# A change to a kernel

A Trainium2 kernel in raw Bass. Each change is traced through the code before it is run; then its result is given, and at the end why.

## The inputs

The reference program's inputs, by name, type and shape:

~~~text
x: float32 [8, 128, 512]
ctx_4096: float32 [8, 128, 512]
mask_BxSxS2_bk0: bool [8, 128, 128]
g_xattn: float32 [1]
g_ffn: float32 [1]
L0_xattn_position_bias: float32 [32, 128, 128]
L0_xattn_ln_weight: float32 [512]
L0_xattn_w_q: float32 [4096, 512]
L0_xattn_w_k: float32 [4096, 512]
L0_xattn_w_v: float32 [4096, 512]
L0_xattn_w_out: float32 [512, 4096]
L0_ffn_base_W: float32 [512, 512]
L0_ffn_base_b: float32 [512]
L0_ffn_router_W: float32 [15, 512]
L0_ffn_router_b: float32 [15]
L0_ffn_A: float32 [8, 16, 512]
L0_ffn_B: float32 [8, 512, 16]
L0_ffn_expert_map: int32 [15]
~~~

## The kernel

This version passes the check below. Parts that the changes do not touch are left out, as marked.

~~~python
from contextlib import ExitStack
import concourse.bass as bass
from concourse import mybir
F32 = mybir.dt.float32
F32R = mybir.dt.float32r
U8 = mybir.dt.uint8
I32 = mybir.dt.int32
ALU = mybir.AluOpType
ACT = mybir.ActivationFunctionType
AX = mybir.AxisListType
P = 128
B, S, D = 8, 128, 512
H, DH = 32, 128
DC = D // P
HALVES = 2
BH = B // HALVES
TH = BH * S
G = H // 2
UNITS = 4 * G
NR, E, R = 15, 8, 16
ER = E * R
RW = ER + 16
LN_EPS = 1e-5
RMS_EPS = 1e-5
LORA_SCALE = 2.0
MASKED = 2.0 ** 100
def build(nc, x, ctxT, mask, g_xattn, g_ffn, bias, lnw, wqk, wv, wo, baseT, base_b, loraR, router_b,
          lora_B, expert_map, out):
    with ExitStack() as ctx:
        def sb(name, shape, dt=F32):
            return ctx.enter_context(nc.sbuf_tensor(name, shape, dt))
        def psum(name, shape):
            return ctx.enter_context(nc.psum_tensor(name, shape, F32))
        def sem(name):
            return ctx.enter_context(nc.semaphore(name))
# ... lines 36 to 66 left out
        tgate = sb("tgate", [P, 2])
        half_neg = sb("half_neg", [P, BH])
        bn6 = sb("bn6", [P, 2, BH, 6])
        mv = sb("mv", [P, 2, BH, 2])
        rstd_in, rstd = sb("rstd_in", [P, 2, BH]), sb("rstd", [P, 2, BH])
        rms_in, rms_r = sb("rms_in", [P, 2, BH]), sb("rms_r", [P, 2, BH])
        negmean = sb("negmean", [P, 2, BH])
# ... lines 74 to 91 left out
        QP = psum("QP", [P, TH])
# ... lines 93 to 123 left out
        q_hi_done, k_hi_done, p_hi_done, a_hi_done = (sem(n) for n in (
            "q_hi_done", "k_hi_done", "p_hi_done", "a_hi_done"))
        q_lo_done, k_lo_done, p_lo_done, a_lo_done = (sem(n) for n in (
            "q_lo_done", "k_lo_done", "p_lo_done", "a_lo_done"))
        small_s_done, small_a_done, exp_done = sem("small_s_done"), sem("small_a_done"), sem("exp_done")
        bm_done, bms_done, a_rest_done = sem("bm_done"), sem("bms_done"), sem("a_rest_done")
# ... lines 130 to 133 left out
        f_w_hi, f_w_lo = sem("f_w_hi"), sem("f_w_lo")
        f_u, f_x1, f_bn, f_mv = sem("f_u"), sem("f_x1"), sem("f_bn"), sem("f_mv")
        f_stat, f_rstd, f_y = sem("f_stat"), sem("f_rstd"), sem("f_y")
        f_yt, f_yhi, f_ylo = sem("f_yt"), sem("f_yhi"), sem("f_ylo")
        f_rl, f_lg, f_chain, f_exp = sem("f_rl"), sem("f_lg"), sem("f_chain"), sem("f_exp")
# ... lines 139 to 141 left out
        def reached(eng, s, n):
            if not isinstance(n, int) or n > 0:
                eng.wait_ge(s, n)
        def f32(ap):
            return ap.bitcast(F32)
        def rows(half):
            return slice(half * TH, (half + 1) * TH)
        def tok(j):
            return slice(j * S, (j + 1) * S)
        def out_tiles_before(u, half, p):
            return 2 * (u - p) - 4
        w_base_hi = qk_hi.ap().rearrange("p a b c d -> p (a b c d)").rearrange("p (c n) -> p c n", c=DC)
        w_base_lo = qk_lo.ap().rearrange("p a b c d -> p (a b c d)").rearrange("p (c n) -> p c n", c=DC)
# ... lines 155 to 161 left out
        RL = [Vb.ap().rearrange("p a b -> p (a b)")[:, 0:2 * RW].rearrange("p (i n) -> p i n", i=2),
# ... lines 163 to 175 left out
        def _(sp):
# ... lines 177 to 182 left out
            sp.dma_start(qk_raw[:, 0, :, :, :], wqk[0, :, :, :, :]).then_inc(ld_qk[0], 16)
            sp.dma_start(row_bc[:, :], lnw.broadcast_to([P, D])).then_inc(ld_lnw, 16)
            sp.dma_start(qk_raw[:, 1, :, :, :], wqk[1, :, :, :, :]).then_inc(ld_qk[1], 16)
            sp.dma_start(bias_sb[:, 0, :], bias[0, :, :]).then_inc(ld_bias[0], 16)
            sp.dma_start(acc[:, BH:B, :], x[:, BH:B, :]).then_inc(ld_x[BH], 16)
            sp.wait_ge(c_lo_done, DC)
            sp.dma_start(stage[:, :, :], ctxT[:, :, rows(1)]).then_inc(ld_c[DC], 16)
            sp.dma_start(bias_sb[:, 1, :], bias[1, :, :]).then_inc(ld_bias[1], 16)
            sp.dma_start(o_raw[:, :, :], wo[0, :, :, :]).then_inc(ld_o, 16)
            sp.dma_start(gate[:, 0:1], g_xattn.broadcast_to([P, 1])).then_inc(ld_gate, 16)
            sp.dma_start(gate[:, 1:2], g_ffn.broadcast_to([P, 1])).then_inc(ld_gate, 16)
            sp.dma_start(rb_bc[:, :], router_b.broadcast_to([P, NR])).then_inc(ld_small, 16)
            sp.dma_start(emap[:, :], expert_map.broadcast_to([P, NR])).then_inc(ld_small, 16)
            def next_group(g):
                sp.wait_ge(qk_lo_done, 2 * g + 1)
                sp.dma_start(qk_raw[:, 0, :, :, :], wqk[2 * g + 2, :, :, :, :]).then_inc(ld_qk[0], 16)
                sp.wait_ge(wv_lo_done, g + 1)
                sp.dma_start(v_raw[:, :, :], wv[g + 1, :, :, :]).then_inc(ld_wv, 16)
                sp.wait_ge(qk_lo_done, 2 * g + 2)
                sp.dma_start(qk_raw[:, 1, :, :, :], wqk[2 * g + 3, :, :, :, :]).then_inc(ld_qk[1], 16)
                sp.wait_ge(bm_done, 4 * g + 3)
                sp.dma_start(bias_sb[:, 0, :], bias[2 * g + 2, :, :]).then_inc(ld_bias[0], 16)
                sp.wait_ge(bm_done, 4 * g + 4)
                sp.dma_start(bias_sb[:, 1, :], bias[2 * g + 3, :, :]).then_inc(ld_bias[1], 16)
                sp.wait_ge(wo_lo_done, g + 1)
                sp.dma_start(o_raw[:, :, :], wo[g + 1, :, :, :]).then_inc(ld_o, 16)
            next_group(0)
            sp.wait_ge(xn_done, B)
            sp.dma_start(row_bc[:, :], base_b.broadcast_to([P, D])).then_inc(ld_bb, 16)
            sp.wait_ge(c_lo_done, 2 * DC)
            sp.dma_start(stage[:, :, :], baseT).then_inc(ld_base, 16)
            with sp.Fori(1, G - 1) as g:
                next_group(g)
            sp.wait_ge(wv_lo_done, G)
            sp.dma_start(v_raw[:, :, 0:RW], loraR).then_inc(ld_lora, 16)
            sp.wait_ge(qk_lo_done, 2 * G)
            sp.dma_start(x_again, x[:, 0:BH, :]).then_inc(ld_x2[0], 16)
            sp.wait_ge(wo_lo_done, G)
            sp.dma_start(o_raw[:, 0, :], lora_B).then_inc(ld_loraB, 16)
            sp.wait_ge(f_u, BH)
            sp.dma_start(x_again, x[:, BH:B, :]).then_inc(ld_x2[1], 16)
            for j in range(B):
                sp.wait_ge(f_out, j + 1)
                sp.dma_start(out[:, j, :], out_ring[j % 2]).then_inc(stored[j % 2], 16)
            for done in stored:
                sp.wait_ge(done, 16 * (B // 2))
        @block.gpsimd
        def _(pool):
            pool.memset(ident[:, :], 0.0).then_inc(ident_zero, 1)
            pool.memset(half_neg[:, :], -0.5).then_inc(consts_done, 1)
            pool.iota(eidx[:, :], pattern=[[1, E]], base=0, channel_multiplier=0).then_inc(consts_done, 1)
            pool.wait_ge(ident_zero, 1)
            pool.affine_select(out=ident[:, :], in_=ident[:, :], compare_op=ALU.not_equal, fill=1.0,
                               base=0, pattern=[[-1, P]], channel_multiplier=1).then_inc(ident_done, 1)
            pool.wait_ge(consts_done, 2)
            def split_qk_lo(n, p):
                pool.wait_ge(qk_hi_done, n + 1)
                pool.tensor_tensor(qk_lo[:, p, :, :, :], qk_raw[:, p, :, :, :], f32(qk_hi[:, p, :, :, :]),
                                   ALU.subtract).then_inc(qk_lo_done, 1)
            def split_wv_lo(g):
                pool.wait_ge(wv_hi_done, g + 1)
                pool.tensor_tensor(v_lo[:, :, :], v_raw[:, :, :], f32(v_hi[:, :, :]),
                                   ALU.subtract).then_inc(wv_lo_done, 1)
            def root(h):
                pool.wait_ge(stats_done, 3 * h + 1)
                pool.tensor_tensor(rstd[:, h, :], rstd_in[:, h, :], half_neg[:, :], ALU.pow).then_inc(rstd_done, 1)
                pool.wait_ge(stats_done, 3 * h + 3)
                pool.tensor_tensor(rms_r[:, h, :], rms_in[:, h, :], half_neg[:, :], ALU.pow).then_inc(rms_done, 1)
            def bias_and_mask(g, s):
                t, p, half = 4 * g + s, s % 2, s // 2
                reached(pool, bms_done, t)
                if s < 2:
                    pool.wait_ge(ld_bias[p], 16 * (g + 1))
                if isinstance(g, int) and t == 0:
                    pool.wait_ge(mask_done, 1)
                one = bias_sb[:, p, :].rearrange("p (a k) -> p a k", a=1)
                pool.tensor_tensor(bm[:, :, :], maskneg[:, half * BH:(half + 1) * BH, :],
                                   one.broadcast_to([P, BH, S]), ALU.add).then_inc(bm_done, 1)
            def step(g, s):
                t, first = 4 * g + s, isinstance(g, int) and g == 0
                if not (first and t < 1):
                    reached(pool, s_done, t - 1)
                    pool.wait_ge(small_s_done, t)
                    pool.wait_ge(bm_done, t)
                    pool.tensor_tensor(bms[:, :, :], bm[:, :, :], small_s[:, :, :], ALU.add).then_inc(bms_done, 1)
                if not (first and t < 2):
                    a_remainder(t - 2, ((s - 2) % 4) // 2, s % 2)
                if s == 3 and not (isinstance(g, int) and g == G - 1):
                    split_qk_lo(2 * g + 2, 0)
                if s == 0 and not first:
                    split_qk_lo(2 * g + 1, 1)
                bias_and_mask(g, s)
                if s == 2 and not (isinstance(g, int) and g == G - 1):
                    split_wv_lo(g + 1)
            def a_remainder(u, half, p):
                reached(pool, a_lo_done, u)
                pool.wait_ge(small_a_done, u + 1)
                pool.wait_ge(a_hi_done, u + 1)
                pool.tensor_tensor(a_rest[:, :], small_a[:, :], f32(A_hi[:, half, p, :]),
                                   ALU.subtract).then_inc(a_rest_done, 1)
            def context_lo(c):
                pool.wait_ge(c_hi_done, DC + c + 1)
                pool.tensor_tensor(cT_lo[:, c, rows(1)], stage[:, c, :], f32(cT_hi[:, c, rows(1)]),
                                   ALU.subtract).then_inc(c_lo_done, 1)
            split_wv_lo(0)
            root(0)
            split_qk_lo(0, 0)
            split_qk_lo(1, 1)
            step(0, 0)
            context_lo(0)
            root(1)
            for c in range(1, DC):
                context_lo(c)
            for s in range(1, 4):
                step(0, s)
            with pool.Fori(1, G - 1) as g:
                for s in range(4):
                    step(g, s)
            for s in range(4):
                step(G - 1, s)
            def bms_last():
                reached(pool, s_done, UNITS - 1)
                pool.wait_ge(small_s_done, UNITS)
                pool.wait_ge(bm_done, UNITS)
                pool.tensor_tensor(bms[:, :, :], bm[:, :, :], small_s[:, :, :], ALU.add).then_inc(bms_done, 1)
            def late_low(n, dst, src, hi):
                pool.wait_ge(f_w_hi, n + 1)
                pool.tensor_tensor(dst, src, f32(hi), ALU.subtract).then_inc(f_w_lo, 1)
            def late_root(h):
                pool.wait_ge(f_stat, h + 1)
                pool.tensor_tensor(rstd[:, h, :], rstd_in[:, h, :], half_neg[:, :], ALU.pow).then_inc(f_rstd, 1)
            late_low(0, v_lo[:, :, 0:RW], v_raw[:, :, 0:RW], v_hi[:, :, 0:RW])
            late_low(1, w_base_lo[:, 0:2, :], stage[:, 0:2, :], w_base_hi[:, 0:2, :])
            late_root(0)
            bms_last()
            a_remainder(UNITS - 2, 1, 0)
            late_low(2, w_base_lo[:, 2:4, :], stage[:, 2:4, :], w_base_hi[:, 2:4, :])
            late_low(3, w_loraB_lo, o_raw[:, 0, :], w_loraB_hi)
            a_remainder(UNITS - 1, 1, 1)
            pool.wait_ge(f_tb, 1)
            for j in range(B):
                if j == 2:
                    late_root(1)
                pool.wait_ge(f_x1, j + 1)
                reached(pool, f_out, j - 1)
                if j < 2:
                    pool.wait_ge(exp_done, UNITS)
                    pool.wait_ge(bms_done, UNITS)
                pool.tensor_tensor(x1b[j % 2], acc[:, j, :], row_bc[:, :], ALU.add).then_inc(f_x1b, 1)
        @block.scalar
        def _(act):
            def high(dst, src, done):
                act.activation(dst, src, ACT.Copy).then_inc(done, 1)
            def context_hi(h, c):
                act.wait_ge(ld_c[c if h == 0 else DC], 16)
                high(cT_hi[:, c, rows(h)], stage[:, c, :], c_hi_done)
            def centred(j):
                h, i = j // BH, j % BH
                act.wait_ge(mean_done, h + 1)
                act.activation(acc[:, j, :], acc[:, j, :], ACT.Identity,
                               bias=negmean[:, h, i:i + 1]).then_inc(centred_done, 1)
            def hidden(j):
                h, i = j // BH, j % BH
                act.wait_ge(rstd_done, h + 1)
                act.wait_ge(xn_done, j + 1)
                act.activation(acc[:, j, :], acc[:, j, :], ACT.Identity,
                               scale=rstd[:, h, i:i + 1]).then_inc(hidden_done, 1)
            def x_hi(j):
                act.wait_ge(xt_psum, j + 1)
                high(xT_hi[:, :, tok(j)], xT_bank[j].rearrange("p (c n) -> p c n", c=DC), x_hi_done)
            def split_qk_hi(g, p):
                act.wait_ge(ld_qk[p], 16 * (g + 1))
                reached(act, k_done, 4 * g - 1 + p)
                high(qk_hi[:, p, :, :, :], qk_raw[:, p, :, :, :], qk_hi_done)
            def split_wv_hi(g):
                act.wait_ge(ld_wv, 16 * (g + 1))
                reached(act, v_done, 4 * g)
                high(v_hi[:, :, :], v_raw[:, :, :], wv_hi_done)
            def split_wo_hi(g):
                act.wait_ge(ld_o, 16 * (g + 1))
                reached(act, o_done, 8 * g)
                high(o_hi[:, :, :], o_raw[:, :, :], wo_hi_done)
            def small_scores(u):
                act.wait_ge(scores_done, u + 1)
                reached(act, bms_done, u)
                act.activation(small_s[:, :, :], Sb[:, :, 1, :], ACT.Copy).then_inc(small_s_done, 1)
            def attention_hi(u, half, p):
                act.wait_ge(pv_done, u + 1)
                reached(act, o_done, out_tiles_before(u, half, p))
                high(A_hi[:, half, p, :].rearrange("p (b q) -> p b q", b=BH), Ab[:, :, 0, :], a_hi_done)
                reached(act, a_rest_done, u)
                act.activation(small_a[:, :].rearrange("p (b q) -> p b q", b=BH), Ab[:, :, 1, :],
                               ACT.Copy).then_inc(small_a_done, 1)
            def exponentials(u):
                act.wait_ge(max_done, u + 1)
                reached(act, norm_done, u)
                for i in range(BH):
                    last = act.activation(p_exp[:, i, :], s_sb[:, i, :], ACT.Exp, bias=negmax[:, i:i + 1],
                                          accum_out=rowsum[:, i:i + 1])
                last.then_inc(exp_done, 1)
            def probs_hi(u):
                act.wait_ge(pt_done, u + 1)
                reached(act, pv_done, u)
                high(P_hl[:, :, 0, :], QP[:, :].rearrange("p (b q) -> p b q", b=BH), p_hi_done)
            def v_piece_hi(v, i):
                act.wait_ge(v_done, v + 1)
                if i == 0:
                    reached(act, pv_done, v - 2)
                if i == 2:
                    reached(act, pv_done, v - 2)
                bank = V_bank1 if isinstance(v, int) and v == 1 else Vb[:, :, :]
                high(V_hi[:, 2 * i:2 * i + 2, :], bank, v_hi_done)
            def q_hi(t):
                act.wait_ge(q_done, t + 1)
                reached(act, scores_done, t)
                high(Q_hi[:, :], QP[:, :], q_hi_done)
            def k_hi(t):
                act.wait_ge(k_done, t + 1)
                reached(act, scores_done, t)
                high(K_hl[:, :, 0, :], Kb[:, :].rearrange("p (b k) -> p b k", b=BH), k_hi_done)
            def step(g, s):
                t = 4 * g + s
                first, last = (isinstance(g, int) and g == n for n in (0, G - 1))
                small_scores(t - 1)
                if first and s == 1:
                    q_hi(t)
                    for j in range(BH, B):
                        x_hi(j)
                    exponentials(t - 1)
                else:
                    attention_hi(t - 2, ((s - 2) % 4) // 2, s % 2)
                    exponentials(t - 1)
                    q_hi(t)
                if last and s == 3:
                    feed_forward_hi(0)
                    feed_forward_hi(1)
                k_hi(t)
                if first and s < 3:
                    hidden(BH + 2 * s - 2)
                    hidden(BH + 2 * s - 1)
                if s == 3 and not last:
                    split_qk_hi(g + 1, 0)
                if s == 0:
                    split_qk_hi(g, 1)
                probs_hi(t - 1)
                if not (last and s == 3):
                    v_piece_hi(t + 1, (s + 1) % 4)
                if s == 2:
                    if not last:
                        split_wv_hi(g + 1)
                    split_wo_hi(g)
            def feed_forward_hi(n):
                if n == 0:
                    act.wait_ge(ld_lora, 16)
                    act.wait_ge(v_done, UNITS)
                    high(v_hi[:, :, 0:RW], v_raw[:, :, 0:RW], f_w_hi)
                elif n == 1:
                    act.wait_ge(ld_base, 16)
                    act.wait_ge(k_done, UNITS - 1)
                    high(w_base_hi[:, 0:2, :], stage[:, 0:2, :], f_w_hi)
                elif n == 2:
                    act.wait_ge(k_done, UNITS)
                    high(w_base_hi[:, 2:4, :], stage[:, 2:4, :], f_w_hi)
                else:
                    act.wait_ge(ld_loraB, 16)
                    act.wait_ge(pv_done, UNITS - 2)
                    high(w_loraB_hi, o_raw[:, 0, :], f_w_hi)
            split_wv_hi(0)
            for c in range(DC):
                context_hi(0, c)
            centred(0)
            split_qk_hi(0, 0)
# ... lines 455 to 473 left out
                step(0, s)
                if s == 1:
                    act.wait_ge(ld_gate, 32)
                    act.activation(tgate[:, :], gate[:, :], ACT.Tanh).then_inc(tanh_done, 1)
            with act.Fori(1, G - 1) as g:
                for s in range(4):
                    step(g, s)
            for s in range(4):
                step(G - 1, s)
            def y_hi(j):
                act.wait_ge(f_yt, j + 1)
                high(xT_hi[:, :, tok(j)], yT_bank[j % 2].rearrange("p (c n) -> p c n", c=DC), f_yhi)
            def route_exp(h):
                act.wait_ge(f_lg, h + 1)
                act.activation(le[:, :, :], lg[:, :, :], ACT.Exp).then_inc(f_exp, 1)
            def hw_hi(h):
                act.wait_ge(f_hwt, h + 1)
                reached(act, f_base, BH * h)
                high(hwT_hi[:, :], Kb[:, :], f_hwhi)
            small_scores(UNITS - 1)
            y_hi(0)
            y_hi(1)
            attention_hi(UNITS - 2, 1, 0)
            y_hi(2)
            exponentials(UNITS - 1)
            y_hi(3)
            feed_forward_hi(2)
            feed_forward_hi(3)
            probs_hi(UNITS - 1)
            route_exp(0)
            attention_hi(UNITS - 1, 1, 1)
            hw_hi(0)
            for j in range(BH, B):
                y_hi(j)
            route_exp(1)
            hw_hi(1)
        @block.vector
        def _(dve):
            def low(dst, src, hi, done):
                dve.tensor_tensor(dst, src, f32(hi), ALU.subtract).then_inc(done, 1)
            def context_lo(c):
                dve.wait_ge(c_hi_done, c + 1)
                low(cT_lo[:, c, rows(0)], stage[:, c, :], cT_hi[:, c, rows(0)], c_lo_done)
            def layernorm_stats(h):
                for i in range(BH):
                    dve.wait_ge(ld_x[i if h == 0 else BH], 16)
                    dve.bn_stats(bn6[:, h, i, :], acc[:, BH * h + i, :]).then_inc(bn_done, 1)
                for i in range(BH):
                    dve.wait_ge(bn_done, 2 * BH * h + i + 1)
                    dve.bn_aggr(mv[:, h, i, :], bn6[:, h, i, :]).then_inc(bn_done, 1)
                dve.wait_ge(bn_done, 2 * BH * (h + 1))
                dve.tensor_scalar(rstd_in[:, h, :], mv[:, h, :, 1], LN_EPS, None, ALU.add).then_inc(stats_done, 1)
                dve.tensor_scalar(negmean[:, h, :], mv[:, h, :, 0], -1.0, None, ALU.mult).then_inc(mean_done, 1)
            def rms_stats(h):
                dve.wait_ge(rstd_done, h + 1)
                dve.tensor_tensor(rms_in[:, h, :], mv[:, h, :, 1], rstd[:, h, :], ALU.mult).then_inc(ms_done, 1)
                dve.wait_ge(ms_done, h + 1)
                dve.tensor_tensor(rms_in[:, h, :], rms_in[:, h, :], rstd[:, h, :], ALU.mult).then_inc(stats_done, 1)
                dve.wait_ge(stats_done, 3 * h + 2)
                dve.tensor_scalar(rms_in[:, h, :], rms_in[:, h, :], RMS_EPS, None, ALU.add).then_inc(stats_done, 1)
            def norm_scales(h):
                dve.wait_ge(rms_done, h + 1)
                dve.tensor_tensor(norm_scale[:, h, :], rstd[:, h, :], rms_r[:, h, :], ALU.mult).then_inc(scale_done, 1)
            def normed(j):
                h, i = j // BH, j % BH
                if j == 0:
                    dve.wait_ge(ld_lnw, 16)
                if i == 0:
                    dve.wait_ge(scale_done, h + 1)
                dve.wait_ge(centred_done, j + 1)
                if j >= BH:
                    dve.wait_ge(xt_psum, j - BH + 1)
                dve.scalar_tensor_tensor(out=xn_at[j % BH], in0=acc[:, j, :], scalar=norm_scale[:, h, i:i + 1],
                                         in1=row_bc[:, :], op0=ALU.mult, op1=ALU.mult).then_inc(xn_done, 1)
            def x_lo(j):
                dve.wait_ge(x_hi_done, j + 1)
                low(xT_lo[:, :, tok(j)], xT_bank[j].rearrange("p (c n) -> p c n", c=DC),
                    xT_hi[:, :, tok(j)], x_lo_done)
            def mask_valid():
                dve.wait_ge(ld_mask, 16)
                dve.tensor_reduce(valid[:, :], mask8, AX.X, ALU.max).then_inc(valid_done, 1)
            def mask_negative():
                dve.tensor_scalar(maskneg[:, :, :], mask8, 1.0, MASKED, ALU.subtract, ALU.mult).then_inc(mask_done, 1)
            def scores(u):
                reached(dve, exp_done, u)
                dve.wait_ge(bms_done, u + 1)
                dve.tensor_tensor(s_sb[:, :, :], Sb[:, :, 0, :], bms[:, :, :], ALU.add).then_inc(s_done, 1)
                dve.wait_ge(s_done, u + 1)
                dve.tensor_reduce(negmax[:, :], s_sb[:, :, :], AX.X, ALU.max, negate=True).then_inc(max_done, 1)
            def attention_lo(u, half, p):
                dve.wait_ge(a_rest_done, u + 1)
                dve.tensor_tensor(A_lo[:, half, p, :].rearrange("p (b q) -> p b q", b=BH), Ab[:, :, 0, :],
                                  a_rest[:, :].rearrange("p (b q) -> p b q", b=BH), ALU.add).then_inc(a_lo_done, 1)
            def normalise(u, half):
                dve.wait_ge(exp_done, u + 1)
                dve.reciprocal(rinv[:, :], rowsum[:, :]).then_inc(rinv_done, 1)
                dve.wait_ge(rinv_done, u + 1)
                dve.tensor_tensor(rscale[:, :], rinv[:, :], valid[:, half * BH:(half + 1) * BH],
                                  ALU.mult).then_inc(rscale_done, 1)
                dve.wait_ge(rscale_done, u + 1)
                reached(dve, pt_done, u)
                scale = rscale[:, :].rearrange("p (b o) -> p b o", o=1).broadcast_to([P, BH, S])
                dve.tensor_tensor(p_norm[:, :, :], p_exp[:, :, :], scale, ALU.mult).then_inc(norm_done, 1)
            def probs_lo(u):
                dve.wait_ge(p_hi_done, u + 1)
                low(P_hl[:, :, 1, :], QP[:, :].rearrange("p (b q) -> p b q", b=BH), P_hl[:, :, 0, :], p_lo_done)
            def v_piece_lo(v, i):
                dve.wait_ge(v_hi_done, v + 1)
                bank = V_bank1 if isinstance(v, int) and v == 1 else Vb[:, :, :]
                low(V_lo[:, 2 * i:2 * i + 2, :], bank, V_hi[:, 2 * i:2 * i + 2, :], v_lo_done)
            def add_out(n, j):
                dve.wait_ge(o_done, n + 1)
                dve.tensor_tensor(acc[:, j, :], Ob[:, :], acc[:, j, :], ALU.add).then_inc(acc_done, 1)
            def q_lo(t):
                dve.wait_ge(q_hi_done, t + 1)
                low(Q_lo[:, :], QP[:, :], Q_hi[:, :], q_lo_done)
            def k_lo(t):
                dve.wait_ge(k_hi_done, t + 1)
                low(K_hl[:, :, 1, :], Kb[:, :].rearrange("p (b k) -> p b k", b=BH), K_hl[:, :, 0, :], k_lo_done)
            def split_wo_lo(g):
                dve.wait_ge(wo_hi_done, g + 1)
                low(o_lo[:, :, :], o_raw[:, :, :], o_hi[:, :, :], wo_lo_done)
            def step(g, s):
                t = 4 * g + s
                first, last = (isinstance(g, int) and g == n for n in (0, G - 1))
                if first and s == 3:
                    dve.wait_ge(hidden_done, B)
                if s == 3:
                    split_wo_lo(g)
                if first and s == 1:
                    x_lo(4)
                    dve.wait_ge(xt_psum, 7)
                scores(t - 1)
                if not (first and t < 2):
                    attention_lo(t - 2, ((s - 2) % 4) // 2, s % 2)
                if first and s == 1:
                    q_lo(t)
                    x_lo(5)
                    x_lo(6)
                    x_lo(7)
                normalise(t - 1, ((s - 1) % 4) // 2)
                if not (first and s == 1):
                    q_lo(t)
                if last and s == 3:
                    return
                k_lo(t)
                o, j = t - 3, 2 * ((s - 3) % 4)
                if not (first and t < 3):
                    add_out(2 * o, j)
                probs_lo(t - 1)
                v_piece_lo(t + 1, (s + 1) % 4)
                if not (first and t < 3):
                    add_out(2 * o + 1, j + 1)
            chained = [0]
            def tick(ins):
                chained[0] += 1
                ins.then_inc(f_chain, 1)
                dve.wait_ge(f_chain, chained[0])
            def x_plus_gated(j):
                dve.wait_ge(acc_done, 2 * UNITS - 2 * B + j + 1)
                if j % BH == 0:
                    dve.wait_ge(ld_x2[j // BH], 16)
                    dve.wait_ge(tanh_done, 1)
                dve.scalar_tensor_tensor(out=acc[:, j, :], in0=acc[:, j, :], scalar=tgate[:, 0:1],
                                         in1=x_again[:, j % BH, :], op0=ALU.mult, op1=ALU.add).then_inc(f_u, 1)
            def x1(j):
                n = 2 * UNITS - B + j
                dve.wait_ge(o_done, n + 1)
                dve.wait_ge(f_u, j + 1)
                dve.scalar_tensor_tensor(out=acc[:, j, :], in0=late_bank[n], scalar=tgate[:, 0:1],
                                         in1=acc[:, j, :], op0=ALU.mult, op1=ALU.add).then_inc(f_x1, 1)
            def x1_spread(j):
                dve.wait_ge(f_x1, j + 1)
                dve.bn_stats(bn6[:, j // BH, j % BH, :], acc[:, j, :]).then_inc(f_bn, 1)
            def x1_stats(j):
                dve.wait_ge(f_bn, j + 1)
                dve.bn_aggr(mv[:, j // BH, j % BH, :], bn6[:, j // BH, j % BH, :]).then_inc(f_mv, 1)
            def half_x1(h):
                for i in range(BH + 2):
                    if i < BH:
                        x1(BH * h + i)
                    if 0 < i <= BH:
                        x1_spread(BH * h + i - 1)
                    if i > 1:
                        x1_stats(BH * h + i - 2)
                ffn_rstd_in(h)
            def ffn_rstd_in(h):
                dve.wait_ge(f_mv, BH * (h + 1))
                dve.tensor_scalar(rstd_in[:, h, :], mv[:, h, :, 1], LN_EPS, None, ALU.add).then_inc(f_stat, 1)
            def y(j):
                h, i = j // BH, j % BH
                if i == 0:
                    dve.wait_ge(f_rstd, h + 1)
                if j == 0:
                    dve.wait_ge(f_w_lo, 1)
                reached(dve, f_yt, j - 1)
                dve.tensor_scalar(y_ring[j % 2], acc[:, j, :], mv[:, h, i, 0:1], rstd[:, h, i:i + 1],
                                  ALU.subtract, ALU.mult).then_inc(f_y, 1)
            def y_lo(j):
                dve.wait_ge(f_yhi, j + 1)
                low(xT_lo[:, :, tok(j)], yT_bank[j % 2].rearrange("p (c n) -> p c n", c=DC),
                    xT_hi[:, :, tok(j)], f_ylo)
            def router_constants():
                dve.wait_ge(ld_small, 32)
                dve.wait_ge(consts_done, 2)
                tick(dve.tensor_copy(emap_f[:, :], emap[:, :]))
                tick(dve.tensor_copy(eidx_f[:, :], eidx[:, :]))
                for e in range(E):
                    ins = dve.tensor_scalar(onehot[:, e, :], emap_f[:, :], eidx_f[:, e:e + 1], LORA_SCALE,
                                            ALU.is_equal, ALU.mult)
                tick(ins)
                dve.wait_ge(ld_bb, 16)
                dve.wait_ge(tanh_done, 1)
                dve.tensor_scalar(row_bc[:, :], row_bc[:, :], tgate[:, 1:2], None, ALU.mult).then_inc(f_tb, 1)
            def route(h):
                for k in range(2):
                    dve.wait_ge(f_rl, 2 * h + k + 1)
                    bc = rb_bc[:, :].rearrange("p (a n) -> p a n", a=1).broadcast_to([P, 2, NR])
                    tick(dve.tensor_tensor(lg[:, 2 * k:2 * k + 2, :], RL[k][:, :, ER:ER + NR], bc, ALU.add))
                tick(dve.tensor_reduce(lmax[:, :], lg[:, :, :], AX.X, ALU.max))
                top = lmax[:, :].rearrange("p (b o) -> p b o", o=1).broadcast_to([P, BH, NR])
                dve.tensor_tensor(lg[:, :, :], lg[:, :, :], top, ALU.subtract).then_inc(f_lg, 1)
                dve.wait_ge(f_exp, h + 1)
                tick(dve.tensor_reduce(lsum[:, :], le[:, :, :], AX.X, ALU.add))
                tick(dve.reciprocal(lrec[:, :], lsum[:, :]))
                inv = lrec[:, :].rearrange("p (b o) -> p b o", o=1).broadcast_to([P, BH, NR])
                tick(dve.tensor_tensor(probs[:, :, :], le[:, :, :], inv, ALU.mult))
                for i in range(BH):
                    ins = dve.max(top8[:, i, :], probs[:, i, :])
                tick(ins)
                for i in range(BH):
                    ins = dve.match_replace(rest[:, i, :], top8[:, i, :], probs[:, i, :], 0.0)
                tick(ins)
                tick(dve.tensor_tensor(chosen[:, :, :], probs[:, :, :], rest[:, :, :], ALU.subtract))
                sel = chosen[:, :, :].rearrange("p i (a n) -> p i a n", a=1).broadcast_to([P, BH, E, NR])
                one = onehot[:, :, :].rearrange("p (a e) n -> p a e n", a=1).broadcast_to([P, BH, E, NR])
                tick(dve.tensor_tensor(picked[:, :, :, :], sel, one, ALU.mult))
                tick(dve.tensor_reduce(we[:, :, :], picked[:, :, :, :], AX.X, ALU.add))
                reached(dve, f_hwt, h)
                dve.wait_ge(pt_done, UNITS)
# ... lines 714 to 718 left out
            def hw_lo(h):
                dve.wait_ge(f_hwhi, h + 1)
                low(hwT_lo[:, :], Kb[:, :], hwT_hi[:, :], f_hwlo)
            def result(j):
                dve.wait_ge(f_base, j + 1)
                dve.wait_ge(f_x1b, j + 1)
                reached(dve, stored[j % 2], 16 * (j // 2))
                dve.scalar_tensor_tensor(out=out_ring[j % 2], in0=base_bank[j % BH], scalar=tgate[:, 1:2],
                                         in1=x1b[j % 2], op0=ALU.mult, op1=ALU.add).then_inc(f_out, 1)
            for c in range(DC):
                context_lo(c)
            layernorm_stats(0)
            mask_valid()
            rms_stats(0)
            mask_negative()
            norm_scales(0)
            v_piece_lo(0, 0)
            for j in range(BH):
                normed(j)
            v_piece_lo(1, 1)
            for j in range(BH):
                x_lo(j)
            layernorm_stats(1)
            k_lo(0)
            q_lo(0)
            rms_stats(1)
            norm_scales(1)
            for j in range(BH, B):
                normed(j)
            for s in range(1, 4):
                step(0, s)
            router_constants()
            with dve.Fori(1, G - 1) as g:
                for s in range(4):
                    step(g, s)
            for s in range(4):
                step(G - 1, s)
                if s == 1:
                    for j in range(BH):
                        x_plus_gated(j)
            half_x1(0)
            k_lo(UNITS - 1)
            probs_lo(UNITS - 2)
            y(0)
            y(1)
            y_lo(0)
            y(2)
            y_lo(1)
            y(3)
            scores(UNITS - 1)
            y_lo(2)
            attention_lo(UNITS - 2, 1, 0)
            y_lo(3)
            normalise(UNITS - 1, 1)
            for j in range(BH, B):
                x_plus_gated(j)
            probs_lo(UNITS - 1)
            route(0)
            attention_lo(UNITS - 1, 1, 1)
            hw_lo(0)
            half_x1(1)
            result(0)
            y(4)
            result(1)
            y(5)
            y_lo(4)
            y(6)
            y_lo(5)
            y(7)
            y_lo(6)
            y_lo(7)
            result(2)
            result(3)
            route(1)
            hw_lo(1)
            for j in range(BH, B):
                result(j)
        @block.tensor
        def _(pe):
            def product(dst, w_hi, w_lo, m_hi, m_lo, start, stop):
                pe.matmul(dst, w_lo, m_hi, start=start, stop=False)
                pe.matmul(dst, w_hi, m_lo, start=False, stop=False)
                return pe.matmul(dst, w_hi, m_hi, start=False, stop=stop)
            def x_transpose(j):
                pe.wait_ge(xn_done, j + 1)
                if j >= BH:
                    pe.wait_ge(x_lo_done, 5 if j == 7 else j - BH + 1)
                for c in range(DC):
                    last = pe.transpose(xT_bank[j][:, c * P:(c + 1) * P], xn_at[j % BH][:, c * P:(c + 1) * P],
                                        ident[:, :])
                last.then_inc(xt_psum, 1)
            def project(bank, p, which, source_hi, source_lo, half, done):
                for c in range(DC):
                    last = product(bank, qk_hi[:, p, which, c, :], qk_lo[:, p, which, c, :],
                                   source_hi[:, c, rows(half)], source_lo[:, c, rows(half)], c == 0, c == DC - 1)
                last.then_inc(done, 1)
            def v_piece(v, g, i):
                in_other = isinstance(v, int) and v == 1
                if not in_other:
                    reached(pe, v_lo_done, v)
                bank = V_bank1 if in_other else Vb[:, :, :]
                if i == 0:
                    pe.wait_ge(wv_lo_done, g + 1)
                for k in range(2):
                    j = 2 * i + k
                    for c in range(DC):
                        last = product(bank[:, k, :], cT_hi[:, c, tok(j)], cT_lo[:, c, tok(j)],
                                       v_hi[:, c, :], v_lo[:, c, :], c == 0, c == DC - 1)
                last.then_inc(v_done, 1)
            def out_tile(n, g, j):
                bank = late_bank.get(n, Ob[:, :]) if isinstance(n, int) else Ob[:, :]
                if isinstance(n, int) and n > 2 * UNITS - B:
                    reached(pe, f_x1, n - 1 - (2 * UNITS - B))
                else:
                    reached(pe, acc_done, n)
                half, b = j // BH, j % BH
                if j == 0:
                    pe.wait_ge(wo_lo_done, g + 1)
                if j % BH == 0:
                    pe.wait_ge(a_lo_done, 4 * g + 2 * half + 2)
                for p in range(2):
                    last = product(bank, A_hi[:, half, p, tok(b)], A_lo[:, half, p, tok(b)],
                                   o_hi[:, p, :], o_lo[:, p, :], p == 0, p == 1)
                last.then_inc(o_done, 1)
            def transpose_probs(u):
                pe.wait_ge(norm_done, u + 1)
                for b in range(BH):
                    last = pe.transpose(QP[:, tok(b)], p_norm[:, b, :], ident[:, :])
                last.then_inc(pt_done, 1)
            def scores(u):
                pe.wait_ge(q_lo_done, u + 1)
                pe.wait_ge(k_lo_done, u + 1)
                reached(pe, s_done, u)
                reached(pe, small_s_done, u)
                for b in range(BH):
                    pe.matmul(Sb[:, b, :, :], Q_hi[:, tok(b)], K_hl[:, b, :, :], start=True, stop=False)
                    last = pe.matmul(Sb[:, b, 0, :], Q_lo[:, tok(b)], K_hl[:, b, 0, :], start=False, stop=True)
                last.then_inc(scores_done, 1)
            def apply_probs(u, half, p, v_pieces):
                pe.wait_ge(p_lo_done, u + 1)
                pe.wait_ge(v_lo_done, v_pieces)
                reached(pe, a_lo_done, u)
                reached(pe, small_a_done, u)
                for b in range(BH):
                    j, cols = BH * half + b, slice(p * DH, (p + 1) * DH)
                    pe.matmul(Ab[:, b, :, :], V_hi[:, j, cols], P_hl[:, b, :, :], start=True, stop=False)
                    last = pe.matmul(Ab[:, b, 0, :], V_lo[:, j, cols], P_hl[:, b, 0, :], start=False, stop=True)
                last.then_inc(pv_done, 1)
            def y_transpose(j):
                pe.wait_ge(f_y, j + 1)
                reached(pe, f_ylo, j - 1)
                if j == 0:
                    pe.wait_ge(p_lo_done, UNITS - 1)
                if j == 1:
                    pe.wait_ge(k_lo_done, UNITS)
                if j == BH:
                    pe.wait_ge(f_x1, B)
                for c in range(DC):
                    last = pe.transpose(yT_bank[j % 2][:, c * P:(c + 1) * P], y_ring[j % 2][:, c * P:(c + 1) * P],
                                        ident[:, :])
                last.then_inc(f_yt, 1)
            def q_of(t, g, s):
                if s < 2:
                    pe.wait_ge(qk_lo_done, 2 * g + s % 2 + 1)
                reached(pe, p_lo_done, t - 1)
                project(QP[:, :], s % 2, 0, xT_hi, xT_lo, s // 2, q_done)
            def k_of(t, g, s):
                if s < 2:
                    pe.wait_ge(qk_lo_done, 2 * g + s % 2 + 1)
                reached(pe, k_lo_done, t)
                project(Kb[:, :], s % 2, 1, cT_hi, cT_lo, s // 2, k_done)
            def step(g, s):
                t = 4 * g + s
                first, last = (isinstance(g, int) and g == n for n in (0, G - 1))
                final = last and s == 3
                if first and s == 1:
                    k_of(t, g, s)
                    scores(0)
                q_of(t, g, s)
                if final:
                    pe.wait_ge(v_lo_done, UNITS)
                    for j in range(BH):
                        out_tile(2 * UNITS - 8 + j, g, j)
                if not (first and s == 1):
                    k_of(t, g, s)
                o, j = t - 3, 2 * ((s - 3) % 4)
                og = g if s == 3 else g - 1
                outs = not final and not (first and t < 3)
                if outs:
                    out_tile(2 * o, og, j)
                if first and s == 1:
                    for n in range(BH, B):
                        x_transpose(n)
                    pe.wait_ge(c_lo_done, 2 * DC)
                if not final:
                    v_piece(t + 1, g + (s == 3), (s + 1) % 4)
                pe.wait_ge(q_lo_done, t + 1)
                transpose_probs(t - 1)
                if outs:
                    out_tile(2 * o + 1, og, j + 1)
                scores(t)
                if final:
                    y_transpose(0)
                    y_transpose(1)
                u_half, u_p = ((s - 1) % 4) // 2, (s - 1) % 2
                u_g4 = 4 * (g if s > 0 else g - 1)
                apply_probs(t - 1, u_half, u_p, u_g4 + 2 * u_half + 2)
            pe.wait_ge(c_lo_done, DC)
            v_piece(0, 0, 0)
            v_piece(1, 0, 1)
            pe.wait_ge(ident_done, 1)
            for j in range(BH):
                x_transpose(j)
            k_of(0, 0, 0)
            pe.wait_ge(x_lo_done, BH)
            q_of(0, 0, 0)
            pe.wait_ge(v_lo_done, 2)
            step(0, 1)
            pe.wait_ge(x_lo_done, B)
            step(0, 2)
            step(0, 3)
            with pe.Fori(1, G - 1) as g:
                for s in range(4):
                    step(g, s)
            for s in range(4):
                step(G - 1, s)
            def lora_and_router(h):
                pe.wait_ge(f_w_lo, 1)
                reached(pe, f_hw, h)
                if h == 0:
# ... lines 949 to 957 left out
            def base(j):
                i = j % BH
                pe.wait_ge(f_w_lo, 3)
                if j == 0:
                    pe.wait_ge(s_done, UNITS)
                    pe.wait_ge(small_s_done, UNITS)
                if j == 2:
                    pe.wait_ge(a_lo_done, UNITS)
                reached(pe, f_out, j - BH + 1)
                for c in range(DC):
                    product(base_bank[i], xT_hi[:, c, tok(j)], xT_lo[:, c, tok(j)],
                            w_base_hi[:, c, :], w_base_lo[:, c, :], c == 0, False)
            def hw_transpose(h):
                pe.wait_ge(f_hw, h + 1)
                pe.wait_ge(f_ylo, BH * (h + 1))
                for i in range(BH):
                    last = pe.transpose(Kb[:, tok(i)], hw[:, i, :], ident[:, :])
                last.then_inc(f_hwt, 1)
            def lora_out(j):
                i = j % BH
                pe.wait_ge(f_hwlo, j // BH + 1)
                pe.wait_ge(f_w_lo, 4)
                product(base_bank[i], hwT_hi[:, tok(i)], hwT_lo[:, tok(i)], w_loraB_hi, w_loraB_lo,
                        False, True).then_inc(f_base, 1)
            y_transpose(2)
            y_transpose(3)
            lora_and_router(0)
            pe.wait_ge(f_ylo, BH)
            transpose_probs(UNITS - 1)
            base(0)
            apply_probs(UNITS - 1, 1, 1, UNITS)
            base(1)
            hw_transpose(0)
# ... lines 991 to 997 left out
            lora_out(1)
            y_transpose(4)
            y_transpose(5)
            base(3)
            y_transpose(6)
            y_transpose(7)
            lora_out(2)
            lora_out(3)
# ... lines 1006 to 1015 left out
_INPUTS = ["x", "ctxT", "mask", "g_xattn", "g_ffn", "bias", "lnw", "wqk", "wv", "wo", "baseT", "base_b",
           "loraR", "router_b", "lora_B", "expert_map"]
def kernel(x, ctx_4096, mask_BxSxS2_bk0, g_xattn, g_ffn, L0_xattn_position_bias, L0_xattn_ln_weight,
# ... lines 1019 to 1023 left out
    def by_chunk(w):
        return np.asarray(w).reshape(-1, DC, P).transpose(2, 1, 0)
    def heads(w, n):
        return np.asarray(w).reshape(H // n, n * DH, DC, P).transpose(0, 3, 2, 1)
    given = {
        "x": np.asarray(x).transpose(1, 0, 2),
# ... lines 1030 to 1048 left out
    args = [nc.dram_tensor(n, given[n].shape, mybir.dt.from_np(given[n].dtype), kind="ExternalInput").ap()
            for n in _INPUTS]
    args.append(nc.dram_tensor("out", (P, B, D), F32, kind="ExternalOutput").ap())
    build(nc, *args)
    result = run_bass_kernel_spmd(nc, [given], core_ids=[0]).results[0]["out"]
    return result.transpose(1, 0, 2)
~~~

## The check

Each version is built for the chip and then run in the instruction-level simulator with its race detector on. The run must end, and the outputs must be finite and agree with the reference within bounds. A version can fail by a data race, a semaphore race, a deadlock, NaN or inf, wrong values, a read of memory that it has not written, or a refusal by the build. The simulator fills memory that was never written with NaN and refuses most reads of bytes that still belong to an earlier tile.

## Change 1, to the kernel above

~~~diff
--- before.py
+++ after.py
@@ -206,9 +206,9 @@
                 sp.dma_start(bias_sb[:, 1, :], bias[2 * g + 3, :, :]).then_inc(ld_bias[1], 16)
                 sp.wait_ge(wo_lo_done, g + 1)
                 sp.dma_start(o_raw[:, :, :], wo[g + 1, :, :, :]).then_inc(ld_o, 16)
-            next_group(0)
             sp.wait_ge(xn_done, B)
             sp.dma_start(row_bc[:, :], base_b.broadcast_to([P, D])).then_inc(ld_bb, 16)
+            next_group(0)
             sp.wait_ge(c_lo_done, 2 * DC)
             sp.dma_start(stage[:, :, :], baseT).then_inc(ld_base, 16)
             with sp.Fori(1, G - 1) as g:
@@ -308,12 +308,14 @@
             def late_low(n, dst, src, hi):
                 pool.wait_ge(f_w_hi, n + 1)
                 pool.tensor_tensor(dst, src, f32(hi), ALU.subtract).then_inc(f_w_lo, 1)
-            def late_root(h):
-                pool.wait_ge(f_stat, h + 1)
-                pool.tensor_tensor(rstd[:, h, :], rstd_in[:, h, :], half_neg[:, :], ALU.pow).then_inc(f_rstd, 1)
+            def late_root(r):
+                h, pair = r // 2, slice(2 * (r % 2), 2 * (r % 2) + 2)
+                pool.wait_ge(f_stat, r + 1)
+                pool.tensor_tensor(rstd[:, h, pair], rstd_in[:, h, pair], half_neg[:, 0:2], ALU.pow).then_inc(f_rstd, 1)
             late_low(0, v_lo[:, :, 0:RW], v_raw[:, :, 0:RW], v_hi[:, :, 0:RW])
             late_low(1, w_base_lo[:, 0:2, :], stage[:, 0:2, :], w_base_hi[:, 0:2, :])
             late_root(0)
+            late_root(1)
             bms_last()
             a_remainder(UNITS - 2, 1, 0)
             late_low(2, w_base_lo[:, 2:4, :], stage[:, 2:4, :], w_base_hi[:, 2:4, :])
@@ -322,7 +324,8 @@
             pool.wait_ge(f_tb, 1)
             for j in range(B):
                 if j == 2:
-                    late_root(1)
+                    late_root(2)
+                    late_root(3)
                 pool.wait_ge(f_x1, j + 1)
                 reached(pool, f_out, j - 1)
                 if j < 2:
@@ -425,7 +428,9 @@
                 if s == 0:
                     split_qk_hi(g, 1)
                 probs_hi(t - 1)
-                if not (last and s == 3):
+                if last and s == 3:
+                    feed_forward_hi(2)
+                else:
                     v_piece_hi(t + 1, (s + 1) % 4)
                 if s == 2:
                     if not last:
@@ -497,7 +502,6 @@
             y_hi(2)
             exponentials(UNITS - 1)
             y_hi(3)
-            feed_forward_hi(2)
             feed_forward_hi(3)
             probs_hi(UNITS - 1)
             route_exp(0)
@@ -656,14 +660,16 @@
                         x1_spread(BH * h + i - 1)
                     if i > 1:
                         x1_stats(BH * h + i - 2)
-                ffn_rstd_in(h)
-            def ffn_rstd_in(h):
-                dve.wait_ge(f_mv, BH * (h + 1))
-                dve.tensor_scalar(rstd_in[:, h, :], mv[:, h, :, 1], LN_EPS, None, ALU.add).then_inc(f_stat, 1)
+                    if i % 2 and i > 1:
+                        ffn_rstd_in(2 * h + i // 2 - 1)
+            def ffn_rstd_in(r):
+                dve.wait_ge(f_mv, 2 * r + 2)
+                h, pair = r // 2, slice(2 * (r % 2), 2 * (r % 2) + 2)
+                dve.tensor_scalar(rstd_in[:, h, pair], mv[:, h, pair, 1], LN_EPS, None, ALU.add).then_inc(f_stat, 1)
             def y(j):
                 h, i = j // BH, j % BH
-                if i == 0:
-                    dve.wait_ge(f_rstd, h + 1)
+                if i % 2 == 0:
+                    dve.wait_ge(f_rstd, j // 2 + 1)
                 if j == 0:
                     dve.wait_ge(f_w_lo, 1)
                 reached(dve, f_yt, j - 1)
@@ -682,6 +688,7 @@
                     ins = dve.tensor_scalar(onehot[:, e, :], emap_f[:, :], eidx_f[:, e:e + 1], LORA_SCALE,
                                             ALU.is_equal, ALU.mult)
                 tick(ins)
+            def gated_base_b():
                 dve.wait_ge(ld_bb, 16)
                 dve.wait_ge(tanh_done, 1)
                 dve.tensor_scalar(row_bc[:, :], row_bc[:, :], tgate[:, 1:2], None, ALU.mult).then_inc(f_tb, 1)
@@ -747,6 +754,8 @@
                 normed(j)
             for s in range(1, 4):
                 step(0, s)
+                if s == 2:
+                    gated_base_b()
             router_constants()
             with dve.Fori(1, G - 1) as g:
                 for s in range(4):
@@ -756,16 +765,16 @@
                 if s == 1:
                     for j in range(BH):
                         x_plus_gated(j)
-            half_x1(0)
             k_lo(UNITS - 1)
             probs_lo(UNITS - 2)
+            half_x1(0)
             y(0)
             y(1)
             y_lo(0)
             y(2)
+            scores(UNITS - 1)
             y_lo(1)
             y(3)
-            scores(UNITS - 1)
             y_lo(2)
             attention_lo(UNITS - 2, 1, 0)
             y_lo(3)
@@ -896,30 +905,34 @@
                     scores(0)
                 q_of(t, g, s)
                 if final:
+                    k_of(t, g, s)
+                    pe.wait_ge(q_lo_done, t + 1)
+                    transpose_probs(t - 1)
                     pe.wait_ge(v_lo_done, UNITS)
                     for j in range(BH):
                         out_tile(2 * UNITS - 8 + j, g, j)
+                    scores(t)
+                    y_transpose(0)
+                    y_transpose(1)
+                    apply_probs(t - 1, 1, 0, 4 * g + 4)
+                    return
                 if not (first and s == 1):
                     k_of(t, g, s)
                 o, j = t - 3, 2 * ((s - 3) % 4)
                 og = g if s == 3 else g - 1
-                outs = not final and not (first and t < 3)
+                outs = not (first and t < 3)
                 if outs:
                     out_tile(2 * o, og, j)
                 if first and s == 1:
                     for n in range(BH, B):
                         x_transpose(n)
                     pe.wait_ge(c_lo_done, 2 * DC)
-                if not final:
-                    v_piece(t + 1, g + (s == 3), (s + 1) % 4)
+                v_piece(t + 1, g + (s == 3), (s + 1) % 4)
                 pe.wait_ge(q_lo_done, t + 1)
                 transpose_probs(t - 1)
                 if outs:
                     out_tile(2 * o + 1, og, j + 1)
                 scores(t)
-                if final:
-                    y_transpose(0)
-                    y_transpose(1)
                 u_half, u_p = ((s - 1) % 4) // 2, (s - 1) % 2
                 u_g4 = 4 * (g if s > 0 else g - 1)
                 apply_probs(t - 1, u_half, u_p, u_g4 + 2 * u_half + 2)
~~~

### Trace

1. The hunks in diff order.
 - SP: the `row_bc` load of `base_b` (after `xn_done` B) moves ahead of `next_group(0)`.
 - Pool: `late_root` works on pairs `r` = 0..3, over `rstd`, `rstd_in`, `half_neg[:, 0:2]`, `f_stat` and `f_rstd`.
 - Pool: calls become 0, 1 before `bms_last`, and 2, 3 at `j == 2`.
 - ACT: `feed_forward_hi(2)` moves into the final step, after `probs_hi`. It touches `w_base_hi[:, 2:4]`, `stage`, `f_w_hi`.
 - DVE: `ffn_rstd_in(r)` is called inside `half_x1`, and `y` waits `f_rstd` by pair.
 - DVE: `gated_base_b` is split off and called after `step(0, 2)`. It touches `row_bc`, `tgate`, `f_tb`.
 - DVE tail: `k_lo(63)` and `probs_lo(62)` precede `half_x1(0)`, and `scores(63)` precedes `y_lo(1)`.
 - PE: the final step runs `k_of`, `transpose_probs` ahead of the four out tiles, then `scores`, two y transposes, `apply_probs`, return. Banks: QP, Kb, Sb, Ab, and the late banks.

2. SP. Can `sp.wait_ge(xn_done, B)` starve something that xn_done needs? `normed(4..7)` waits `scale_done` 2, `centred_done` up to 8 and `xt_psum` up to 4. The first four x transposes give xt_psum 4, and none of these needs a group-1 load. The first reader of a group-1 load is `split_qk_hi(1, 0)` at ACT `step(0, 3)`. The old contents of `row_bc` are read only by `normed`, and xn_done 8 means all eight reads completed. No cycle and no overwrite here.

3. `gated_base_b` on DVE after `step(0, 2)`. It waits `ld_bb` 16, whose DMA now follows only xn_done 8, and `tanh_done` 1. The tanh is issued on ACT after its `step(0, 1)` and waits `ld_gate` 32; both gate loads are issued on SP before the moved line. ACT's step 1 needs nothing that DVE does after its step 2. Pool reads `row_bc` only after `f_tb` 1. `router_constants` keeps `ld_small` and `consts_done`; the tanh wait it lost is not needed, since it does not read `tgate`. Later `tgate` readers have `tanh_done` in `x_plus_gated`. The def stands at the level of `router_constants`, before its use.

4. Pair statistics. `half_x1(0)`, i = 3: `x1(3)`, `x1_spread(2)`, `x1_stats(1)`, then `ffn_rstd_in(0)` waiting `f_mv` 2, which stats 0 and 1 give. i = 5: `x1_stats(3)`, then `ffn_rstd_in(1)` waiting 4, available. For h = 1 the calls are r = 2 waiting 6 and r = 3 waiting 8, available. i = 1 is excluded by `i > 1`. So f_stat reaches 4, one per r.

5. Pool roots: r = 0 writes `rstd[:, 0, 0:2]`, r = 3 writes `rstd[:, 1, 2:4]`; `half_neg[:, 0:2]` has the same shape [P, 2]. `y(0)` waits f_rstd 1, `y(2)` 2, `y(4)` 3, `y(6)` 4, and odd j follows its pair on the same queue. Does `late_root(1)` overwrite something `y(0)` reads? It writes columns 2 and 3 while y(0) reads column 0, so they are disjoint. `y(0)` also reads `mv`, completed by the f_mv 4 wait inside r = 1. Old readers of `rstd` on ACT are closed by `dve.wait_ge(hidden_done, B)`.

6. `feed_forward_hi(2)`. UNITS = 64. Flat `qk_hi` is 2·2·4·128 = 2048 columns, so `w_base_hi[:, 2:4]` is columns 1024..2047, slot p = 1. Unit 63 uses p = 1 for both projections. The function still has `act.wait_ge(k_done, UNITS)`. Since q_of(63) precedes k_of(63) and the Trainium skill says MATMULs start and complete in program order, both reads are finished. `stage` is ready from the `ld_base` wait of n = 1, earlier on ACT. The f_w_hi increments remain in order 0, 1, 2, 3, so Pool's count waits keep their meaning. Pool's `late_low(2)` overwrites `qk_lo` after f_w_hi 3, hence after k_done 64.

7. PE final step, t = 63. `q_of`: p_lo_done 62, from DVE `probs_lo(61)` in step 62. `k_of`: k_lo_done 63, from `k_lo(62)`, so Kb is free. Then q_lo_done 64, then `transpose_probs(62)` on norm_done 63. Is QP still being read by Q evacuation? `pe.wait_ge(q_lo_done, t + 1)` comes before it, and `q_lo` itself waits q_hi_done 64. QP is free.

8. Out tiles 120..123: acc_done 120 for n = 120, nothing for 121, f_x1 1 for 122, f_x1 2 for 123. Their a_lo wait is 62 and wo_lo 16; `split_wo_lo(15)` heads DVE's last step. Could a late bank be QP or Kb, now freshly written? The definition of `late_bank` is in left-out lines. In the earlier order QP held unit 63's unread Q at that point. A Kb tile at 123 would have been overwritten by k_of(63) without a wait for x1(3). The retained `v_lo_done` UNITS wait and the two-deep f_x1 waits point to Ob and Vb, neither of which the move touches. This stays an inference for n = 121.

9. Does the new order form a cycle? DVE: `scores(62)`, `attention_lo(61)`, `normalise(62)`, `q_lo(63)`, `k_lo(63)` (k_hi 64), `probs_lo(62)` (p_hi 63), then `half_x1(0)`. ACT: `q_hi(63)`, n = 0 (v_done 64), n = 1 (k_done 63), `k_hi(63)`, `probs_hi(62)` (pt_done 63), n = 2. PE produces k_done 64 and pt_done 63 before any out tile, and their waits need only DVE up to `q_lo(63)`. So DVE clears `probs_lo(62)` and reaches x1(0), which meets f_x1 1 for tile 122. In the old DVE order half_x1 came first, and PE's p_lo need came later; both sides moved together. That question closes.

10. Continuing. Pool: late_low 0 and 1, roots 0 and 1 on f_stat 1 and 2, `bms_last`. PE `scores(63)`: k_lo 64, s_done 63, small_s 63, all given. ACT `small_scores(63)` follows. `y_transpose(0)` needs f_y 1 and p_lo 63; `y_transpose(1)` needs f_y 2 and k_lo 64. `y(1)` needs no f_yt. `y_lo(0)` gets f_yhi 1, and `y(2)` gets f_yt 1.

11. Moved `scores(63)`: bms_done 64 comes from `bms_last`, which needs s_done 63, small_s 64 and bm 64, none after y(2). It writes `s_sb` after exp_done 63. Meanwhile PE `apply_probs(62, 1, 0, 64)` needs p_lo 63, v_lo 64, a_lo 62 and small_a 62; the old formula also gave half 1, p 0, 60 + 2 + 2 = 64. Then ACT `attention_hi(62)`, Pool `a_remainder(62)`, and DVE `attention_lo(62)` after `y(3)` and `y_lo(2)`. `y_transpose(2)` gets f_y 3 and f_ylo 1; `y_transpose(3)` gets f_y 4 and f_ylo 2. `exponentials(63)` gets max_done 64 without needing y_hi(3). The chain drains.

12. Second half: Pool at j = 2 waits f_stat 3 and 4 from `half_x1(1)`, which precedes `result(0)` and `y(4)` on DVE and needs nothing from those roots. No loop. Left-out lines (`route`, `lora_and_router`, lines 991 to 997) are unchanged.

13. Reused buffers in the tail: `k_lo(63)` overwrites `K_hl` only after `k_hi(63)` waited scores_done 63; `probs_lo(62)` overwrites `P_hl` after `probs_hi` waited pv_done 62. The y transposes into QP and Kb hold the p_lo 63 and k_lo 64 waits.

14. No fault was found. The riskiest access is `transpose_probs(62)` into QP ahead of the out tiles, closed by `pe.wait_ge(q_lo_done, t + 1)`. The residual risk is the unseen `late_bank` map and unseen aliases. A pass is expected.

Verdict before the run: it passes the check (chance of passing: 88 in 100).

### Result

The version passed the check.

## Why change 1 passed

A near version deadlocked:

~~~text
DeadlockException: Deadlock detected!
simulate(): machine quiescent with 7 timeline(s) still parked — deadlock:
  Core 0: DVE waits for SP, SP waits for PL, PL waits for ACT, ACT waits for DVE.
  The program has branches, so an instruction said to be still to come may never run.
  Core 0: DVE is stuck at I-1055 (EventSemaphore, just before kernel.py:694): ld_bb (Sem125) is 0 and must be >= 16. SP I-88 (DMACopy, kernel.py:211) would add 16, but comes 2 instructions after I-84, where SP is stuck.
[cut]
~~~

From that version to this one:

~~~diff
--- before.py
+++ after.py
@@ -207,7 +207,7 @@
                 sp.wait_ge(wo_lo_done, g + 1)
                 sp.dma_start(o_raw[:, :, :], wo[g + 1, :, :, :]).then_inc(ld_o, 16)
-            next_group(0)
             sp.wait_ge(xn_done, B)
             sp.dma_start(row_bc[:, :], base_b.broadcast_to([P, D])).then_inc(ld_bb, 16)
+            next_group(0)
             sp.wait_ge(c_lo_done, 2 * DC)
             sp.dma_start(stage[:, :, :], baseT).then_inc(ld_base, 16)
~~~

The riskiest change is that DVE now runs `gated_base_b()` after `step(0, 2)`, so `dve.wait_ge(ld_bb, 16)` stands before DVE's `step(0, 3)`. It holds because SP issues the `row_bc` load right after `sp.wait_ge(xn_done, B)`, ahead of `next_group(0)`. The other printed SP wait before it, `sp.wait_ge(c_lo_done, DC)`, is met by DVE's first four `context_lo` calls. The eight `normed` calls stand before DVE's `step(0, 1)` and need no group-1 load. `xn_done` 8 also closes the old reads of `row_bc`.

The near version kept `next_group(0)` first. Its message shows DVE stuck with `ld_bb` at 0 and SP stuck at I-84, ahead of I-88, the load that would add 16. It does not print what SP waits for. As SP waits for Pool, the likely wait is `bm_done` 4. Pool reaches that increment in `step(0, 3)` after `split_qk_lo(2, 0)`, which needs ACT's `split_qk_hi(1, 0)`. Earlier in that ACT step, `exponentials(2)` needs `max_done` 3 from DVE's `scores(2)`, in the step DVE cannot enter. `next_group(0)` also waits for `wo_lo_done` 1, made by `split_wo_lo(0)` in that same DVE step.

The deciding rule comes from the code and the message: a queue cannot pass its wait, so the load must precede SP waits that need later DVE work. Before the change, DVE waited for `ld_bb` only in `router_constants()`, after `step(0, 3)`.

The trace in hindsight. The forecast was right. Steps 2 and 3 decided it: the load "now follows only xn_done 8", and nothing before that count needs group 1. Step 2 is false in "The first reader of a group-1 load is `split_qk_hi(1, 0)` at ACT `step(0, 3)`": ACT's `step(0, 2)` already runs `split_wv_hi(1)`, which waits for `ld_wv` 32. That still comes later than anything `xn_done` 8 needs. Step 3's "only" passes over `sp.wait_ge(c_lo_done, DC)`, which also stands ahead of the load on SP; DVE meets that count before its first `normed`, so the conclusion holds. The trace did not test the load left behind `next_group(0)`. Step 8 rested on the left-out `late_bank` map and called its bank choice an inference; the pass settles that doubt in the simulator. The residual doubt about unseen aliases is settled there too; a chip run is not run.

To carry over. When a wait for a DMA moves earlier on a compute queue, list every wait ahead of that DMA on its issuing queue, and check that none needs work the compute queue does after the moved wait.
